# A change to a kernel

A Trainium2 kernel in raw Bass. Each change is traced through the code before it is run; then its result is given, and at the end why.

## The inputs

From the reference program:

~~~python
kernel_name = 'mk_conv_attn_hybrid_d2_conv_nhwc256_r2_813df9'
~~~

The reference program's inputs, by name, type and shape:

~~~text
x: float32 [2, 32, 32, 128]
L0_conv_qkv_w: float32 [128, 384]
L0_conv_qkv_b: float32 [384]
L0_conv_rpb: float32 [8, 13, 13]
L0_conv_proj_w: float32 [128, 128]
L0_conv_proj_b: float32 [128]
L0_conv_g1_w: float32 [128, 32]
L0_conv_g1_b: float32 [32]
L0_conv_g2_w: float32 [32, 1]
L0_conv_g2_b: float32 [1]
L0_conv_ln_g: float32 [128]
L0_conv_ln_b: float32 [128]
L1_attn_Wt: float32 [128, 32]
L1_attn_Wx: float32 [128, 32]
L1_attn_bh: float32 [32]
L1_attn_Wa: float32 [32, 1]
L1_attn_ba: float32 [1]
L1_ffn_gate_w: float32 [128, 8]
L1_ffn_gate_b: float32 [8]
L1_ffn_w1: float32 [8, 128, 512]
L1_ffn_b1: float32 [8, 512]
L1_ffn_w2: float32 [8, 512, 128]
L1_ffn_b2: float32 [8, 128]
~~~

## The kernel

This version passes the check below. Parts that the changes do not touch are left out, as marked.

~~~python
from contextlib import ExitStack
import numpy as np
import concourse.bass as bass
from concourse import mybir
F32 = mybir.dt.float32
I32 = mybir.dt.int32
U32 = mybir.dt.uint32
ALU = mybir.AluOpType
ACT = mybir.ActivationFunctionType
AX = mybir.AxisListType.X
P = 128
B, HT, WD, C = 2, 32, 32, 128
NT = B * HT * WD
L = HT * WD
ROWS = P // WD
NB = NT // P
# ... lines 17 to 21 left out
NG = 4
TOP, INNER, BOTTOM = range(3)
KEY_ROWS = (ROWS + HALO, ROWS + 2 * HALO, ROWS + HALO)
HW = WD // 2
HQ = P // 2
KW_COLS = HW + HALO
STRIP = HT * KW_COLS
KEYS = tuple(rows * KW_COLS for rows in KEY_ROWS)
KMAX = KEYS[INNER]
# ... lines 31 to 37 left out
RS = 16
BS = RS // 2
# ... lines 40 to 42 left out
QPG = P // U
# ... lines 44 to 53 left out
HL = L // 2
# ... lines 55 to 58 left out
_COLS = [("wqe", C), ("wqo", C), ("wk", C), ("wv", C), ("g1w", GH), ("bqe", 1), ("bqo", 1), ("bk", 1), ("bg1", 1),
         ("g2w", NG), ("g2b", 1), ("bv", C), ("ident", P),
         ("proj", 2 * C), ("sel", NG),
         ("lng", C), ("lnb", C), ("wt", U), ("wx4", P), ("wa", 2 * U), ("gate", NE), ("gateb", NE),
# ... lines 63 to 81 left out
    n, half = divmod(k, 2)
    row, rows = (0, 1) if n == 0 else (HT - 1, 1) if n == BPI else (ROWS * n - HALO, ROWS + 2)
# ... lines 84 to 104 left out
def rsqrt_estimate(nc, link, y, half, w):
    link(nc.vector.tensor_scalar(w.bitcast(I32), half.bitcast(I32), 1, None, ALU.arith_shift_right))
    link(nc.vector.tensor_scalar(y.bitcast(I32), w.bitcast(I32), -1.0, float(0x5F3759DF - (1 << 22) - (1 << 31)),
                                 ALU.mult, ALU.add))
# ... lines 109 to 115 left out
def rsqrt_one(nc, link, y, half, w):
    link(nc.vector.tensor_scalar(w.bitcast(I32), half.bitcast(I32), 1, None, ALU.arith_shift_right))
    link(nc.vector.tensor_scalar(y.bitcast(I32), w.bitcast(I32), -1.0, float(0x5F3759DF - (1 << 22) - (1 << 31)), ALU.mult, ALU.add))
# ... lines 119 to 121 left out
BEGIN = dict(zip(range(RS, NR), [2, 4] + [6 + 3 * k for k in range(12)] + [42, 44]))
# ... lines 123 to 128 left out
        self.block, self.half, self.first, self.units = block, half, first, units
        self.last = first + units - 1
# ... lines 131 to 171 left out
def round_at(t, step):
    return next((rho for rho in range(RS, NR) if step(rho) == t), None)
def block_at(t, step):
    return next((j for j in range(BS, NB) if step(j) == t), None)
def turn_at(t):
    return next(((rho, c) for rho in range(RS, NR) for c in range(CHUNKS)
# ... lines 178 to 184 left out
def turn_uses(t):
    n = sum(r < t for r in ROWS_STEPS)
    n += sum(turn_step(rho, c) < t for rho in range(RS, NR) for c in range(CHUNKS))
    return n + sum(phase_step(p, 2 + half) < t for p in range(NB) for half in range(2))
def sixth_writes(t):
    n = sum(values_step(rho) < t for rho in range(RS, NR))
    return n + sum(phase_step(p, 5) < t for p in range(NB))
def sixth_reads(t):
    n = sum(values_step(2 * j + 1) < t for j in range(BS, NB))
    return n + sum(phase_step(p, 5) < t for p in range(NB))
def misc_uses(t):
    n = sum((sums_step(j) < t) + (spread_step(j) < t) + (project_step(j) < t) for j in range(BS, NB))
    return n + sum(phase_step(p, k) < t for p in range(NB) for k in (8, 9, 10))
def program(nc, cst_d, xT_d, x_d, top_d, inner_d, bottom_d, w1_d, w2_d, b2_d, count_d, xbuf_d, out_d):
    with ExitStack() as ctx:
# ... lines 200 to 204 left out
        def c_(name, lo=0, hi=None):
            a, b = CST[name]
            return cst[:, a + lo:(a + hi if hi is not None else b)]
        xT = sb("xT", [P, 2 * B * STRIP])
# ... lines 209 to 220 left out
        def key_columns(frm, half):
            return bank(frm).rearrange("p (r w) -> p r w", w=WD)[:, :, first_col(half):first_col(half) + KW_COLS]
# ... lines 223 to 239 left out
        size = max(btab_cols + 3 * NG * KMAX + 2 * CHUNKS * NG * P, 2 * NE * FF + TILES * C + 2 * PLACED * P)
# ... lines 241 to 245 left out
        prob = [back[:, o + i * NG * KMAX:o + (i + 1) * NG * KMAX].rearrange("p (g k) -> p g k", g=NG)
                for i in range(3)]
        o += 3 * NG * KMAX
        pts = [back[:, o + i * CHUNKS * NG * P:o + (i + 1) * CHUNKS * NG * P].rearrange("p (c k) -> p c k", c=CHUNKS)
# ... lines 250 to 260 left out
        ots = [sb(f"ots{i}", [P, 2 * P]) for i in range(2)]
        otn = [sb(f"otn{i}", [P, 2 * P]) for i in range(2)]
        mn = [sb(f"mn{i}", [P, NG]) for i in range(3)]
# ... lines 264 to 267 left out
        k4 = sb("k4", [P, NT])
# ... lines 269 to 301 left out
        ps = ctx.enter_context(nc.psum_tensor("ps", [P, 8 * 512], F32))
        def bank(i, lo=0, hi=512):
            return ps[:, 512 * i + lo:512 * i + hi]
# ... lines 305 to 310 left out
        q_ready, k_ready, v_ready, g1_ready = sem("q_ready"), sem("k_ready"), sem("v_ready"), sem("g1_ready")
        gz_done, gt_ready = sem("gz_done"), sem("gt_ready")
        s_done, n_ready, p_ready, pt_done = sem("s_done"), sem("n_ready"), sem("p_ready"), sem("pt_done")
        ptd_ready, pta_ready, pv_done = sem("ptd_ready"), sem("pta_ready"), sem("pv_done")
        ots_ready, z_done, rz_ready, zt_done = sem("ots_ready"), sem("z_done"), sem("rz_ready"), sem("zt_done")
        otn_ready, proj_done, y_ready = sem("otn_ready"), sem("proj_done"), sem("y_ready")
# ... lines 317 to 320 left out
        ln_scale, ln_rows, ln_last = sem("ln_scale"), sem("ln_rows"), sem("ln_last")
        t_ready = [sem(f"t_ready{i}") for i in range(4)]
        tT_done, tT_ready = sem("tT_done"), sem("tT_ready")
        k4_done, k4_ready, q4_done, q4_ready = sem("k4_done"), sem("k4_ready"), sem("q4_done"), sem("q4_ready")
# ... lines 325 to 340 left out
        rows_8, rows_12, rows_14, rows_15 = (project_step(j) + 1 for j in (11, 13, 14, 15))
        SCALES = (0, 0, rows_8 + 1, rows_12, rows_14, rows_15, rows_15 + 2)
# ... lines 343 to 369 left out
        def _(sp):
            sp.dma_start(cst[:, 0:CST_FIRST], cst_d[:, 0:CST_FIRST]).then_inc(ld_cst, 16)
            def load_strips(i):
                img, lo = i // 2 * 2 * STRIP, i % 2 * STRIP // 2
                to, frm = (t[:, img:img + 2 * STRIP].rearrange("p (s k) -> p s k", s=2)[:, :, lo:lo + STRIP // 2]
                           for t in (xT, xT_d))
                sp.dma_start(to, frm).then_inc(ld_xT[i], 16)
# ... lines 377 to 400 left out
            def fetch(to, lo, hi, c0, c1, done):
                src = xbuf_d[lo * P:hi * P, c0:c1].rearrange("(n p) c -> p n c", p=P)
                sp.dma_start(to[:, lo:hi, :], src).then_inc(done, 16)
# ... lines 404 to 417 left out
        def _(pool):
# ... lines 419 to 426 left out
            def turns(lo, hi):
                y, half, w = lny[:, lo:hi], lnh[:, lo:hi], lnw[:, lo:hi]
                for _ in range(3):
                    chain(nc.gpsimd.tensor_tensor(w, y, half, ALU.mult))
                    chain(nc.gpsimd.tensor_tensor(w, w, y, ALU.mult))
                    chain(nc.gpsimd.tensor_scalar(w, w, -1.5, 1.0, ALU.add, ALU.mult))
                    chain(nc.gpsimd.tensor_tensor(y, w, y, ALU.mult))
                chain.end()
            def scale_rows(n, lo, hi, plain=False):
                pool.wait_ge(ln_scale, n)
                if plain:
                    turns(lo, hi)
                for j in range(lo, hi):
                    last = nc.gpsimd.tensor_scalar(y_all[:, j, :], y_all[:, j, :], mvs[:, j, 0:1], lny[:, j:j + 1],
                                                   ALU.subtract, ALU.mult)
                chain(last)
                chain.end()
            def weigh_rows(name, op, lo, hi, done=False):
                rows = y_all[:, lo:hi, :]
                last = nc.gpsimd.tensor_tensor(rows, rows, c_(name)[:, None, :].broadcast_to([P, hi - lo, C]), op)
                if done:
                    last.then_inc(ln_rows, 1)
                else:
                    chain(last)
                    chain.end()
            def normal_rows(n, lo, hi, plain=False):
                pool.wait_ge(ln_last, n)
                if plain:
                    turns(lo, hi)
                for j in range(lo, hi):
                    last = nc.gpsimd.tensor_scalar(x_all[:, j, :], y_all[:, j, :], mvs[:, j, 0:1], lny[:, j:j + 1],
# ... lines 458 to 468 stand in the diff
                img = GROUPS[GROUP_AT[u]].block // BPI
                if u >= DEPTH:
                    pool.wait_ge(h_used, u - DEPTH + 1)
                if u in KEYS_NEEDED:
                    pool.wait_ge(k4_ready, KEYS_NEEDED[u])
                    pool.wait_ge(q4_ready, KEYS_NEEDED[u])
                for n, (at, k0, keys, m, _, _) in enumerate(tiles_of_unit(u)):
                    lo, hi = pool_part(u, n)
                    if lo < hi and n < own_tiles(u):
                        last = nc.gpsimd.tensor_scalar(ring[u % DEPTH][:, at + lo:at + hi],
                                                       k4[:, img * L + k0 + lo:img * L + k0 + hi], q4[:, m:m + 1],
                                                       1.0, ALU.add, ALU.mult)
# ... lines 481 to 486 left out
            def scatter(i):
# ... lines 488 to 491 left out
                    pool.wait_ge(xn_ready, NB)
                    pool.wait_ge(ld_xe[0], 16)
                nc.gpsimd.indirect_dma_start(xbuf_d, bass.IndirectOffsetOnAxis(ap=slots[i % 2][:, :], axis=0),
                                             rec[i % 2][:, :], None, bounds_check=NE * CAP - 1,
# ... lines 496 to 502 stand in the diff
                if p is not None:
                    scatter(p)
                for u in sums_at(t):
                    key_query_sums(u)
                p = query_block(t, 6)
# ... lines 508 to 535 stand in the diff
                pool.wait_ge(prb_ready, min(q, 2) + 1)
                for k in range(5 * q, 5 * q + 5):
                    last = nc.gpsimd.tensor_scalar(b2w[:, k, :], b2w[:, k, :], prb[:, k:k + 1], 1.0, ALU.mult, ALU.mult)
                last.then_inc(b2w_ready, 1)
            def send(k):
# ... lines 541 to 556 left out
        def _(pe):
# ... lines 558 to 561 left out
            def own_tokens(i, half):
                at = i // 2 * 2 * STRIP + half * STRIP + i % 2 * STRIP // 2
                off = half * HW - first_col(half)
                return xT[:, at:at + STRIP // 2].rearrange("p (r w) -> p r w", w=KW_COLS)[:, :, off:off + HW]
            def query_key_rows(w, i, to, done):
                for half in range(2):
                    out = (bank(to).rearrange("p (r w) -> p r w", w=WD)[:, :, half * HW:(half + 1) * HW] if w == "wk" else
                           bank(to, half * 256, (half + 1) * 256).rearrange("p (r w) -> p r w", w=HW))
                    last = nc.tensor.matmul(out, c_(w), own_tokens(i, half), start=True, stop=True)
                last.then_inc(done, 1)
# ... lines 572 to 576 left out
            def value_rows(group, to):
                img, first = group // VGROUPS, group % VGROUPS * 4
                for n in range(min(4, VB - first)):
                    row, rows, half = value_window(first + n)
                    at = (2 * img + half) * STRIP + row * KW_COLS
                    last = nc.tensor.matmul(bank(to, n * C, (n + 1) * C)[0:rows * KW_COLS, :],
                                            xT[:, at:at + rows * KW_COLS], c_("wv"), start=True, stop=True)
                return last
            def gate_rows(to):
                for i in range(4):
                    pe.wait_ge(ld_xT[i], 16)
                    for half in range(2):
                        out = bank(to)[i * GH:(i + 1) * GH, :].rearrange("p (r w) -> p r w", w=WD)
                        last = nc.tensor.matmul(out[:, :, half * HW:(half + 1) * HW], c_("g1w"), own_tokens(i, half),
                                                start=True, stop=True)
                last.then_inc(g1_done, 1)
            def gate_sums(to):
                pe.wait_ge(g1_ready, 1)
                for k in range(4):
# ... lines 596 to 602 stand in the diff
                dims = slice(g * HP, (g + 1) * HP)
# ... lines 604 to 617 stand in the diff
                for g in range(2 * pair, 2 * pair + 2):
                    last = score(rho, g, 2 + g % 2)
                last.then_inc(pair_done, 1)
            def turn_chunk(rho, c, to):
                lo, hi = chunk_keys(rho // 2, c)
                for g in range(NG):
                    last = nc.tensor.transpose(bank(to, g * P, (g + 1) * P)[0:hi - lo, :], prob[rho % 3][:, g, lo:hi],
                                               c_("ident"))
                return last
            def turn_probs(rho, c):
                j, r = divmod(rho, 2)
                if c == 0:
                    pe.wait_ge(p_ready, NG * (rho + 1))
# ... lines 631 to 633 left out
            def turn_probs_late(rho, c):
                if c == 0:
                    pe.wait_ge(p_ready, NG * (rho + 1))
# ... lines 637 to 639 left out
            def value_products(rho):
                j, r = divmod(rho, 2)
                out = bank(6, r * P, (r + 1) * P).rearrange("p (r w) -> p r w", w=WD)
                for half in range(2):
                    for c in range(CHUNKS):
                        lo, hi = chunk_keys(j, c)
                        for g in range(NG):
                            at = g * P + half * HQ
                            last = nc.tensor.matmul(out[g * HP:(g + 1) * HP, :, half * HW:(half + 1) * HW],
                                                    vals[0:hi - lo, value_block(j, c, half), 2 * g + r, :],
                                                    pts[r][0:hi - lo, c, at:at + HQ].rearrange("p (r w) -> p r w", w=HW),
                                                    start=(c == 0), stop=(c == CHUNKS - 1))
                return last
            def values(rho):
                pe.wait_ge(ptd_ready, rho + 1)
                pe.wait_ge(pta_ready, rho + 1)
                if rho < RPI:
                    pe.wait_ge(v_ready, values_needed(rho // 2))
                if rho % 2 == 0 and rho:
                    pe.wait_ge(ots_ready, rho // 2)
                value_products(rho).then_inc(pv_done, 1)
            def values_late(t, rho):
                if rho == RS:
                    pe.wait_ge(ots_ready, BS)
# ... lines 664 to 668 left out
            def head_sums(j):
                for r in range(2):
                    last = nc.tensor.matmul(bank(7, r * NG, (r + 1) * NG), ots[j % 2][:, r * P:(r + 1) * P],
                                            c_("sel"), start=True, stop=True)
                return last
            def sums(j):
                pe.wait_ge(ots_ready, j + 1)
                if j:
                    pe.wait_ge(y_ready, j)
                    if 2 * j + 1 in VALUES_AT:
                        pe.wait_ge(v_ready, 4 + VALUES_AT.index(2 * j + 1))
                else:
                    pe.wait_ge(ld_rest, 16)
                    pe.wait_ge(gt_ready, 1)
                head_sums(j).then_inc(z_done, 1)
# ... lines 684 to 688 left out
            def sums_late(t, j):
                pe.wait_ge(sixth_read, sixth_reads(values_step(2 * j + 1)) + 1)
                if j == BS:
                    pe.wait_ge(y_ready, BS)
# ... lines 693 to 710 left out
                return last
            def project(j):
                pe.wait_ge(otn_ready, j + 1)
                project_heads(j).then_inc(proj_done, 1)
            def project_late(t, j):
# ... lines 716 to 722 stand in the diff
            def key_half(half, to):
                pe.wait_ge(tT_ready, half + 1)
                nc.tensor.matmul(bank(to), c_("wx4"), xT[:, half * 512:(half + 1) * 512],
                                 start=True, stop=True).then_inc(k4_done, 1)
            def query_columns(half, to):
                pe.wait_ge(tT_ready, half + 1)
                by4 = xT[:, half * HL:(half + 1) * HL].rearrange("p (m g) -> p g m", g=QPG)
                for g in range(QPG):
                    last = nc.tensor.matmul(bank(to, 0, P)[g * U:(g + 1) * U, :], c_("wt"), by4[:, g, :],
                                            start=True, stop=True)
                last.then_inc(q4_done, 1)
# ... lines 734 to 743 left out
            pe.wait_ge(pads_ready, 1)
            for rho in range(RS):
                if rho + 1 < RS:
                    scores(rho + 1)
                if rho >= 3 and rho % 2:
# ... lines 749 to 760 stand in the diff
                if rho == 0:
                    pe.wait_ge(v_ready, 2)
                    gate_rows(7)
                if rho == 1:
                    gate_sums(7)
# ... lines 766 to 776 stand in the diff
            query_key_rows("wqo", 2, 4, q_done)
            project(BS - 1)
            pe.wait_ge(ptd_ready, RS)
            query_key_rows("wk", 2, 5, k_done)
            def energies(t, half):
# ... lines 782 to 790 left out
                for at, _, keys, _, row, c in (tiles if keys_whole(t) else tiles[half * QPG:(half + 1) * QPG]):
                    to, at = (half, at + half * HL) if keys_whole(t) else (n % 2, at)
                    last = nc.tensor.matmul(bank(to)[c * U:(c + 1) * U, :],
# ... lines 794 to 807 left out
            def turn_main(p, half):
# ... lines 809 to 814 left out
                to = 5 if p == NB - 1 and half else 4
                for k in range(4):
                    last = nc.tensor.transpose(bank(to, k * P, (k + 1) * P),
                                               pm[:, (4 * half + k) * P:(4 * half + k + 1) * P], c_("ident"))
                last.then_inc(turn_done if to == 4 else last_turned, 1)
# ... lines 820 to 846 left out
            def keep_clock(n, to):
                for _ in range(n):
                    nc.tensor.matmul(bank(to, 0, P), c_("ident"), c_("tri"), start=True, stop=True)
# ... lines 850 to 854 left out
            for t in range(END):
                if t == 1:
                    keep_clock(16, 6)
                if t == KEYS_1 + 1:
                    pe.wait_ge(q_ready, 6)
                    turn_tokens(1, 3)
                    pe.wait_ge(k4_ready, 1)
                    query_columns(1, 2)
                    pe.wait_ge(k_ready, 3)
                    key_half(1, 5)
# ... lines 865 to 880 left out
                if t == ENTRY:
                    pe.wait_ge(n_ready, NG * (RPI + 3))
                    query_key_rows("wqe", 3, 2, q_done)
                    query_key_rows("wqo", 3, 3, q_done)
                if t == ENTRY + 3:
                    pe.wait_ge(n_ready, NG * (RPI + 4))
# ... lines 887 to 900 left out
                if t == TOKENS_2:
                    pe.wait_ge(n_ready, NG * NR)
                    turn_tokens(2, 3)
                if t == KEYS_2:
                    key_half(2, 2)
                    query_columns(2, 3)
# ... lines 907 to 909 left out
                if t == rows_15 + 4:
                    query_columns(3, 3)
                if t == rows_15 + 5:
                    pe.wait_ge(q4_ready, 4)
                    key_half(3, 3)
# ... lines 915 to 989 left out
        def _(act):
            act.wait_ge(small_ready, 1)
            def query_rows(img, i, r, frm):
                act.wait_ge(q_done, 4 * img + 2 * i + r + 1)
                nc.scalar.activation(q_par[r][:, i * 512:(i + 1) * 512], bank(frm), ACT.Identity,
                                     bias=sbq[:, r:r + 1], scale=SCALE).then_inc(q_ready, 1)
            def soften(rho, gs):
                j, r = divmod(rho, 2)
                n = KEYS[kind_of(j)]
                for g in gs:
                    act.wait_ge(n_ready, NG * rho + g + 1)
                    p = prob[rho % 3][:, g, 0:n]
                    nc.scalar.activation(p, p, ACT.Exp, bias=mn[rho % 3][:, g:g + 1],
                                         scale=-1.0).then_inc(p_ready, 1)
            def turned(rho):
                act.wait_ge(pt_done, CHUNKS * rho + 1)
                if rho >= 2:
                    act.wait_ge(pv_done, rho - 1)
                n = chunk_keys(rho // 2, 0)[1]
                nc.scalar.activation(pts[rho % 2][0:n, 0, :], bank(4)[0:n, :], ACT.Copy).then_inc(pta_ready, 1)
            def heads_out(j):
                act.wait_ge(pv_done, 2 * j + 2)
                if j >= 2:
                    act.wait_ge(otn_ready, j - 1)
                nc.scalar.activation(ots[j % 2][:, :], bank(6, 0, 2 * P), ACT.Copy).then_inc(ots_ready, 1)
            def tokens_out(half, frm):
                act.wait_ge(tT_done, half + 1)
                nc.scalar.activation(xT[:, half * 512:(half + 1) * 512], bank(frm), ACT.Copy).then_inc(tT_ready, 1)
            def keys_out(half, frm):
                act.wait_ge(k4_done, half + 1)
                nc.scalar.activation(k4[:, half * 512:(half + 1) * 512], bank(frm), ACT.Copy).then_inc(k4_ready, 1)
# ... lines 1021 to 1023 left out
            soften(0, range(NG))
            for rho in range(RS):
                if rho >= 2 and rho % 2 == 0:
                    heads_out((rho - 2) // 2)
                if rho + 1 < RS:
                    soften(rho + 1, (0, 1))
                turned(rho)
                if rho + 1 < RS:
                    soften(rho + 1, (2, 3))
                if rho == RS - 2:
                    tokens_out(0, 0)
                if rho == 0:
                    act.wait_ge(g1_done, 1)
                    nc.scalar.activation(g1, bank(7), ACT.Relu, bias=c_("bg1")).then_inc(g1_ready, 1)
                if rho == 1:
                    act.wait_ge(gz_done, 1)
                    nc.scalar.activation(gt[:, :].rearrange("p (g k) -> p k g", g=NG),
                                         bank(7, 0, NB).rearrange("p (k g) -> p k g", g=NG), ACT.Tanh,
# ... lines 1042 to 1048 stand in the diff
                    known = 1 if t < NEW_KEYS[1] else 2
                    act.wait_ge(k4_ready, known)
                    act.wait_ge(q4_ready, known)
                    if t >= DEPTH:
                        act.wait_ge(h_used, t - DEPTH + 1)
                    for at, k0, keys, m, _, _ in tiles[own:]:
                        last = nc.scalar.activation(ring[t % DEPTH][:, at:at + keys], k4[:, k0:k0 + keys], ACT.Tanh,
                                                    bias=q4[:, m:m + 1])
                if own:
                    to = tiles[own][0] if own < len(tiles) else QPG * L
# ... lines 1059 to 1066 left out
                    last = nc.scalar.activation(ring[t % DEPTH][:, 0:to], ring[t % DEPTH][:, 0:to], ACT.Tanh)
# ... lines 1068 to 1136 left out
        def _(dve):
# ... lines 1138 to 1143 left out
            def key_rows(i, frm):
                dve.wait_ge(k_done, i + 1)
                for half in range(2):
                    last = nc.vector.tensor_scalar(key_strip(half, i % 2), key_columns(frm, half), c_("bk"), None, ALU.add)
                last.then_inc(k_ready, 1)
            def query_rows(i, r, frm):
                dve.wait_ge(q_done, 2 * i + r + 1)
                at = i % 2 * 512
                nc.vector.tensor_scalar(q_par[r][:, at:at + 512], bank(frm), SCALE, sbq[:, r:r + 1], ALU.mult,
                                        ALU.add).then_inc(q_ready, 1)
            def value_rows(group, frm):
# ... lines 1155 to 1157 left out
                if first == 0:
                    nc.vector.tensor_tensor(vals[0:KW_COLS, 0:2, :, 0:HD],
                                            bank(frm, 0, 2 * C)[0:KW_COLS, :].rearrange("p (n h d) -> p n h d", n=2, h=NH),
                                            c_("bv").rearrange("p (h d) -> p h d", h=NH)[0:KW_COLS, None, :, :].broadcast_to(
                                                [KW_COLS, 2, NH, HD]), ALU.add)
                    first, n = 2, 2
                lo = first % 4
                return nc.vector.tensor_tensor(vals[0:keys, first:first + n, :, 0:HD],
                                               bank(frm, lo * C, (lo + n) * C)[0:keys, :].rearrange(
# ... lines 1167 to 1173 stand in the diff
                if g == 0 and 3 <= rho < RS + 3:
# ... lines 1175 to 1188 stand in the diff
                    bias_score(rho, g, 2 + g % 2)
            def turned(rho):
                dve.wait_ge(pt_done, CHUNKS * rho + 2)
                if rho >= 2:
                    dve.wait_ge(pv_done, rho - 1)
                lo, hi = chunk_keys(rho // 2, 1)
                nc.vector.tensor_copy(pts[rho % 2][0:hi - lo, 1, :], bank(5)[0:hi - lo, :]).then_inc(ptd_ready, 1)
            def turned_late(rho, c):
                dve.wait_ge(turn_done, probs_before(rho, c) + 1)
                if rho < RS + 2:
                    dve.wait_ge(pv_done, rho - 1)
# ... lines 1200 to 1220 left out
            def scale_heads(j):
                return nc.vector.tensor_tensor(otn[j % 2][:, :], ots[j % 2][:, :], bank(7, P, 3 * P), ALU.mult)
            def scaled(j):
                dve.wait_ge(zt_done, j + 1)
                dve.wait_ge(ots_ready, j + 1)
                if j >= 2:
                    dve.wait_ge(proj_done, j - 1)
                scale_heads(j).then_inc(otn_ready, 1)
# ... lines 1229 to 1231 left out
            def gate_heads(j):
                return nc.vector.scalar_tensor_tensor(y_all[:, j, :], bank(7, 3 * P, 4 * P), gate[:, j:j + 1], x_all[:, j, :],
                                                      ALU.mult, ALU.add)
            def gated(j):
                dve.wait_ge(proj_done, j + 1)
                gate_heads(j).then_inc(y_ready, 1)
# ... lines 1238 to 1240 left out
            def heads_out_late(t, j):
                dve.wait_ge(sixth_done, sixth_writes(t + 1))
                nc.vector.tensor_copy(ots[j % 2][:, :], bank(6, 0, 2 * P)).then_inc(sixth_read, 1)
            def row_stats(lo, hi):
                for j in range(lo, hi):
                    last = nc.vector.bn_stats(bns[:, j, :], y_all[:, j, :])
                link(last)
                for j in range(lo, hi):
                    last = nc.vector.bn_aggr(mvs[:, j, :], bns[:, j, :])
                link(last)
                link.end()
            def scale(lo, hi, half, w):
                a = slice(lo, hi)
                link(nc.vector.tensor_scalar(half, mvs[:, a, 1], 1e-5, 0.5, ALU.add, ALU.mult))
# ... lines 1255 to 1257 left out
            def estimate(lo, hi):
                a = slice(lo, hi)
                link(nc.vector.tensor_scalar(lnh[:, a], mvs[:, a, 1], 1e-5, 0.5, ALU.add, ALU.mult))
                rsqrt_estimate(nc, link, lny[:, a], lnh[:, a], lnw[:, a])
# ... lines 1262 to 1266 left out
            def normal_rows(to, lo, hi):
                for j in range(lo, hi):
                    last = nc.vector.tensor_scalar(to[:, j, :], y_all[:, j, :], mvs[:, j, 0:1], lny[:, j:j + 1],
                                                   ALU.subtract, ALU.mult)
                link(last)
                link.end()
            def weigh_rows(lo, hi):
                rows = y_all[:, lo:hi, :]
# ... lines 1275 to 1280 stand in the diff
            value_rows(0, 6)
            dve.wait_ge(ld_top, 16)
            bias_scores(0)
            dve.wait_ge(v_done, 2)
            value_rows(1, 7)
            dve.wait_ge(v_done, 3)
            value_rows(2, 6)
            for rho in range(RS):
                j = (rho - 2) // 2
                if rho + 1 < RS:
# ... lines 1291 to 1295 left out
                if rho == 2:
                    dve.wait_ge(gt_ready, 1)
                    link(nc.vector.tensor_scalar(gate[:, :], gt[:, :], 0.5, 0.5, ALU.mult, ALU.add))
                    dve.wait_ge(ld_rest, 16)
                    link(nc.vector.tensor_scalar(osum[:, :], c_("limit"), 0.5 + CAP, 1.0 / P, ALU.subtract, ALU.mult))
                    link.end()
                    dve.wait_ge(ld_x, 16)
                if rho >= 2 and rho % 2 == 0:
# ... lines 1304 to 1309 stand in the diff
                    dve.wait_ge(v_done, k + 1)
# ... lines 1311 to 1329 stand in the diff
                    dve.wait_ge(y_ready, 6)
                    row_stats(4, 6)
                    estimate(4, 6)
                    dve.sem_inc(ln_scale, 1)
                    link.end()
            def key_query_sums(u):
                if u >= DEPTH:
                    dve.wait_ge(h_used, u - DEPTH + 1)
                if u in KEYS_NEEDED:
                    dve.wait_ge(k4_ready, KEYS_NEEDED[u])
                    dve.wait_ge(q4_ready, KEYS_NEEDED[u])
                base = 2 * 512 if u >= T // 2 else 4 * 512
                for n, (at, k0, keys, m, _, _) in enumerate(tiles_of_unit(u)):
                    lo = pool_part(u, n)[1]
                    if lo < keys and n < own_tiles(u):
                        last = nc.vector.tensor_scalar(ring[u % DEPTH][:, at + lo:at + keys],
                                                       ps[:, base + k0 + lo:base + k0 + keys], q4[:, m:m + 1], None, ALU.add)
                last.then_inc(dve_sums, 1)
            def least(n):
# ... lines 1349 to 1351 left out
                if g.half == 0:
                    k = p % BPI
                    nc.vector.tensor_tensor_reduce(out=pmh[:, k, :], in0=bank(n % 2), in1=c_("ba").broadcast_to([P, HL]),
                                                   scale=-1.0, scalar=3e38, op0=ALU.add, op1=ALU.min,
# ... lines 1356 to 1359 left out
                if g.half == 1:
                    link(nc.vector.tensor_tensor_reduce(out=pm[:, HL:L], in0=bank(n % 2), in1=c_("ba").broadcast_to([P, HL]),
                                                        scale=-1.0, scalar=3e38, op0=ALU.add, op1=ALU.min,
# ... lines 1363 to 1367 left out
                nc.vector.tensor_tensor_reduce(out=pm[:, :], in0=ps[:, 0:L], in1=c_("ba").broadcast_to([P, L]),
                                               scale=-1.0, scalar=3e38, op0=ALU.add, op1=ALU.min,
# ... lines 1370 to 1376 left out
            def attended(t, p):
# ... lines 1378 to 1385 left out
                link(nc.vector.scalar_tensor_tensor(r[:, C:2 * C], bank(6, 2 * P, 2 * P + C), rzm[:, :], y_all[:, p, :],
                                                    ALU.mult, ALU.add))
# ... lines 1388 to 1394 left out
                link(nc.vector.tensor_scalar(sv[:, :], mv[:, 1:2], 1e-5, 0.5, ALU.add, ALU.mult))
# ... lines 1396 to 1405 left out
            def route(t, p):
                dve.wait_ge(misc_done, misc_uses(t + 1))
                lg, oha = bank(7, 64, 64 + NE), bank(7, 72, 72 + NE)
                if p < NB - 1:
                    link(nc.vector.tensor_tensor_reduce(out=lg, in0=bank(7, NH, NH + NE), in1=c_("gateb"), scale=1.0,
                                                        scalar=-3e38, op0=ALU.add, op1=ALU.max, accum_out=mx[:, :]))
                else:
                    link(nc.vector.scalar_tensor_tensor(lg, bank(7, NH, NH + NE), sy[:, :], c_("gateb"), ALU.mult, ALU.add))
# ... lines 1414 to 1421 left out
            def slotted(t, p):
# ... lines 1423 to 1427 left out
                link(nc.vector.scalar_tensor_tensor(past, over[:, :], NOWHERE, cum, ALU.mult, ALU.add))
                link(nc.vector.tensor_tensor_reduce(out=past, in0=past, in1=oh[:, :], scale=1.0, scalar=0.0,
                                                    op0=ALU.mult, op1=ALU.add, accum_out=slot[:, :]))
                link(nc.vector.tensor_scalar(slots[p % 2][:, :], slot[:, :], -1.0, None, ALU.add))
                dve.sem_inc(slot_ready, 1)
                if p == NB - 1:
                    dve.wait_ge(ld_count, 16)
                    for i in range(2):
                        a = slice(3 * i * P, 3 * i * P + (3 - i) * P)
                        nc.vector.tensor_scalar(place[:, a], count[:, a], slot[:, :], None,
                                                ALU.is_equal).then_inc(place_ready, 1)
# ... lines 1439 to 1456 stand in the diff
            scale_late(0, 4, 8)
            dve.sem_inc(ln_last, 1)
            link.end()
            normal_rows(y_all, 6, 8)
            weigh_rows(6, 8)
            row_stats(6, 8)
            scale_late(0, 6, 8)
            link.end()
            normal_rows(x_all, 6, 8)
            dve.sem_inc(t_ready[1], 1)
            for t in range(KEYS_1, END):
# ... lines 1468 to 1471 left out
                if t == KEYS_1:
                    tokens_out(1, 3)
                    dve.wait_ge(q4_done, 2)
                    nc.vector.tensor_scalar(q4[:, P:2 * P], bank(2, 0, P), c_("bh"), None, ALU.add).then_inc(q4_ready, 1)
                    keys_out(1, 5)
                if t == TOKENS_2:
                    tokens_out(2, 3)
                if t == KEYS_2:
                    keys_out(2, 2)
                    dve.wait_ge(q4_done, 3)
                    nc.vector.tensor_scalar(q4[:, 2 * P:3 * P], bank(3, 0, P), c_("bh"), None, ALU.add).then_inc(q4_ready, 1)
                if t == rows_15 + 3:
                    tokens_out(3, 3)
                if t == rows_15 + 4:
                    dve.wait_ge(q4_done, 4)
                    nc.vector.tensor_scalar(q4[:, 3 * P:4 * P], bank(3, 0, P), c_("bh"), None, ALU.add).then_inc(q4_ready, 1)
                if t == rows_15 + 5:
                    keys_out(3, 3)
# ... lines 1490 to 1504 left out
                if t in ROWS_STEPS:
                    dve.wait_ge(turn_done, turn_uses(t) + 1)
                    dve.wait_ge(pv_done, RPI)
# ... lines 1508 to 1539 left out
                if t == rows_8:
                    dve.wait_ge(misc_read, misc_uses(t))
                    row_stats(8, 12)
                if t == rows_8 + 1:
                    scale_late(t, 8, 12)
                    dve.sem_inc(ln_scale, 1)
# ... lines 1546 to 1552 stand in the diff
                    dve.sem_inc(ln_scale, 1)
# ... lines 1554 to 1560 stand in the diff
                    dve.sem_inc(ln_scale, 1)
# ... lines 1562 to 1575 stand in the diff
                    normal_rows(x_all, 15, NB)
                    dve.sem_inc(t_ready[3], 1)
            def weights(i):
                lo, hi = PARTS[i]
                dve.wait_ge(ld_xr[i], 16)
                nc.vector.tensor_copy(dest[:, lo:hi], xr[:, lo:hi, C + NE]).then_inc(dest_ready, 1)
                dve.wait_ge(ge_ready, i + 1)
                link(nc.vector.tensor_reduce(zg[:, lo:hi], lge[:, lo:hi, :], AX, ALU.add))
# ... lines 1584 to 1586 left out
            def slots_out(e):
# ... lines 1588 to 1590 left out
                for group in groups:
                    for k in group:
                        dve.wait_ge(w2_done, group[-1] + 1)
                        nc.vector.scalar_tensor_tensor(ye[:, k, :], slot_bank(k), prb[:, k:k + 1], b2w[:, k, :],
                                                       ALU.mult, ALU.add).then_inc(ye_ready, 1)
# ... lines 1596 to 1602 left out
                    nc.vector.tensor_tensor(y, fill[:, 0:n, :], xr[:, group[0]:group[0] + n, 0:C],
                                            ALU.add).then_inc(y_out, n)
# ... lines 1605 to 1610 left out
def _layouts(i):
# ... lines 1612 to 1617 left out
    proj = np.zeros((NG, HP, 2, C), f)
    proj[:, :HD] = a["L0_conv_proj_w"].reshape(NG, 2, HD, C).transpose(0, 2, 1, 3)
    proj[0, HD, 0] = a["L0_conv_proj_b"]
    sel = np.zeros((NG, HP, NG), f)
    sel[np.arange(NG), HD, np.arange(NG)] = 1.0
# ... lines 1623 to 1627 left out
    g2 = np.zeros((NG, GH, NG), f)
    g2[np.arange(NG), :, np.arange(NG)] = a["L0_conv_g2_w"].reshape(1, GH)
    parts = {
        "wqe": heads(qkv[:, :C], 0), "wqo": heads(qkv[:, :C], 1), "wk": qkv[:, C:2 * C], "wv": qkv[:, 2 * C:],
        "g1w": a["L0_conv_g1_w"], "bqe": col(heads(qb[None, :C], 0)), "bqo": col(heads(qb[None, :C], 1)),
        "bk": col(qb[C:2 * C]), "bv": rows(qb[2 * C:]), "ident": np.eye(P, dtype=f), "bg1": col(np.tile(a["L0_conv_g1_b"], NG)),
        "g2w": g2.reshape(P, NG), "g2b": rows(a["L0_conv_g2_b"]), "proj": proj.reshape(P, 2 * C),
        "sel": sel.reshape(P, NG), "lng": rows(a["L0_conv_ln_g"]),
        "lnb": rows(a["L0_conv_ln_b"]), "wt": a["L1_attn_Wt"], "wx4": np.tile(a["L1_attn_Wx"], (1, QPG)),
# ... lines 1637 to 1663 left out
    return {
        "cst": cst, "xT": np.concatenate(strips, axis=1), "x": np.ascontiguousarray(x),
# ... lines 1666 to 1682 left out
~~~

## The check

Each version is built for the chip and then run in the instruction-level simulator with its race detector on. The run must end, and the outputs must be finite and agree with the reference within bounds. A version can fail by a data race, a semaphore race, a deadlock, NaN or inf, wrong values, a read of memory that it has not written, or a refusal by the build. The simulator fills memory that was never written with NaN and refuses most reads of bytes that still belong to an earlier tile. The race detector takes semaphore waits and drains, with what follows from them, as order. Queue order serves between TensorE's matmuls and transposes, except in the row-tile case below; on another engine it does not order a compute instruction's write after an earlier compute instruction's read, whatever the distance. It also counts as data races, when nothing orders them, two engines on one PSUM bank and 32-partition quadrant, reads included; two matmuls from different row tiles of one tiling mode into one bank and quadrant; and two Pool instructions in which different Q7 cores both read or both write the same 16 partitions, the cores being counted from each operand's start partition. A wait on an engine's compute instruction covers its earlier compute instructions. Most reads of SBUF or PSUM bytes last written under another tensor's name are refused, padding included.

## Change 1, to the kernel above

~~~diff
--- before.py
+++ after.py
@@ -458,11 +458,12 @@
                                                    ALU.subtract, ALU.mult)
                 last.then_inc(t_ready[lo // 4], 1)
             pool.wait_ge(ld_rest, 16)
-            scale_rows(1, 0, 4, plain=True)
-            weigh_rows("lng", ALU.mult, 0, 4)
-            weigh_rows("lnb", ALU.add, 0, 4, done=True)
-            normal_rows(1, 0, 4, plain=True)
-            scale_rows(2, 4, 6, plain=True)
+            for n in range(2):
+                scale_rows(n + 1, 2 * n, 2 * n + 2, plain=True)
+                weigh_rows("lng", ALU.mult, 2 * n, 2 * n + 2)
+                weigh_rows("lnb", ALU.add, 2 * n, 2 * n + 2, done=True)
+                normal_rows(n + 1, 2 * n, 2 * n + 2, plain=True)
+            scale_rows(3, 4, 6, plain=True)
             weigh_rows("lng", ALU.mult, 4, 6)
             weigh_rows("lnb", ALU.add, 4, 6, done=True)
             def key_query_sums(u):
@@ -496,7 +497,7 @@
                                              oob_is_err=False).then_inc(scattered[i % 2], 16)
             key_query_sums(1)
             key_query_sums(2)
-            normal_rows(2, 4, 6)
+            normal_rows(3, 4, 6)
             key_query_sums(3)
             for t in range(KEYS_1, END):
                 p = query_block(t, 12)
@@ -508,28 +509,28 @@
                 if p is not None:
                     normed(p)
                 if rows_8 + 2 <= t < rows_8 + 6:
-                    scale_rows(3, t - rows_8 + 6, t - rows_8 + 7)
+                    scale_rows(4, t - rows_8 + 6, t - rows_8 + 7)
                 if t == rows_8 + 6:
                     weigh_rows("lng", ALU.mult, 8, 12)
                 if t == rows_8 + 7:
                     weigh_rows("lnb", ALU.add, 8, 12, done=True)
                 if rows_12 < t <= rows_12 + 4:
-                    normal_rows(3, t - rows_12 + 7, t - rows_12 + 8)
+                    normal_rows(4, t - rows_12 + 7, t - rows_12 + 8)
                 if rows_12 < t <= rows_12 + 2:
-                    scale_rows(4, t - rows_12 + 11, t - rows_12 + 12)
+                    scale_rows(5, t - rows_12 + 11, t - rows_12 + 12)
                 if t == rows_12 + 3:
                     weigh_rows("lng", ALU.mult, 12, 14)
                 if t == rows_12 + 4:
                     weigh_rows("lnb", ALU.add, 12, 14, done=True)
                 if t == rows_14 + 1:
-                    scale_rows(5, 14, 15)
+                    scale_rows(6, 14, 15)
                     weigh_rows("lng", ALU.mult, 14, 15)
                     weigh_rows("lnb", ALU.add, 14, 15, done=True)
                 if rows_14 + 2 <= t < rows_14 + 4:
-                    normal_rows(4, t - rows_14 + 10, t - rows_14 + 11)
+                    normal_rows(5, t - rows_14 + 10, t - rows_14 + 11)
                 if t == rows_15 + 1:
-                    normal_rows(5, 14, 15)
-                    scale_rows(6, 15, NB)
+                    normal_rows(6, 14, 15)
+                    scale_rows(7, 15, NB)
                     weigh_rows("lng", ALU.mult, 15, NB)
                     weigh_rows("lnb", ALU.add, 15, NB, done=True)
             def weighted_bias(q):
@@ -596,7 +597,7 @@
                     last = nc.tensor.matmul(bank(to, k * NG, (k + 1) * NG), g1[:, k * P:(k + 1) * P], c_("g2w"),
                                             start=True, stop=True)
                 last.then_inc(gz_done, 1)
-            def score(rho, g, to):
+            def score(rho, g, to, off=0):
                 j, r = divmod(rho, 2)
                 img, at = divmod(j, BPI)
                 n = KEYS[kind_of(j)]
@@ -604,14 +605,14 @@
                 for half in range(2):
                     q0 = at // 4 * 512 + half * 256 + at % 4 * HQ
                     k0 = half * STRIP + first_row(j) * KW_COLS
-                    last = nc.tensor.matmul(bank(to, 0, n)[half * HQ:(half + 1) * HQ, :],
+                    last = nc.tensor.matmul(bank(to, off, off + n)[half * HQ:(half + 1) * HQ, :],
                                             q_par[r][dims, q0:q0 + HQ], kT[dims, k0:k0 + n], start=True, stop=True)
                 return last
             def scores(rho):
-                if rho:
-                    pe.wait_ge(n_ready, NG * rho)
+                if rho >= 2:
+                    pe.wait_ge(n_ready, NG * (rho - 1))
                 for g in range(NG):
-                    last = score(rho, g, g)
+                    last = score(rho, g, 2 * (rho % 2) + g // 2, g % 2 * KMAX)
                 last.then_inc(s_done, 1)
             def score_pair(rho, pair):
                 pe.wait_ge(n_ready, NG * rho + 2 * pair)
@@ -716,7 +717,7 @@
                 misc_free(t)
                 project_heads(j).then_inc(misc_done, 1)
             def turn_tokens(half, to):
-                pe.wait_ge(t_ready[half], (1, 2, 4, 4)[half])
+                pe.wait_ge(t_ready[half], (2, 2, 4, 4)[half])
                 for k in range(4):
                     last = nc.tensor.transpose(bank(to, k * P, (k + 1) * P), x_all[:, 4 * half + k, :], c_("ident"))
                 last.then_inc(tT_done, 1)
@@ -749,12 +750,15 @@
                     project((rho - 3) // 2)
                 if rho:
                     values(rho - 1)
+                if rho == RS - 1:
+                    query_columns(0, 1)
+                    key_half(0, 0)
                 turn_probs(rho, 0)
                 if rho >= 2 and rho % 2 == 0:
                     sums((rho - 2) // 2)
                 turn_probs(rho, 1)
                 if rho == RS - 2:
-                    pe.wait_ge(n_ready, NG * (RS - 1) + 1)
+                    pe.wait_ge(n_ready, NG * (RS - 1))
                     turn_tokens(0, 0)
                 if rho >= 2 and rho % 2 == 0:
                     spread((rho - 2) // 2)
@@ -766,11 +770,9 @@
                 if rho in VALUES_AT:
                     pe.wait_ge(y_ready, (rho - 1) // 2)
                     value_rows(3 + VALUES_AT.index(rho), 7).then_inc(v_done, 1)
+            values(RS - 1)
+            sums(BS - 1)
             pe.wait_ge(n_ready, NG * RS)
-            query_columns(0, 1)
-            values(RS - 1)
-            key_half(0, 2)
-            sums(BS - 1)
             query_key_rows("wqe", 2, 3, q_done)
             spread(BS - 1)
             pe.wait_ge(pta_ready, RS)
@@ -1042,7 +1044,6 @@
                                          bias=hg2b[:, :], scale=0.5).then_inc(gt_ready, 1)
             act.wait_ge(q4_done, 1)
             nc.scalar.activation(q4[:, 0:P], bank(1, 0, P), ACT.Identity, bias=c_("bh")).then_inc(q4_ready, 1)
-            heads_out(BS - 1)
             def hidden_units(t):
                 tiles, own = tiles_of_unit(t), own_tiles(t)
                 if own < len(tiles):
@@ -1167,7 +1168,7 @@
                                                    "p (n h d) -> p n h d", n=n, h=NH),
                                                c_("bv").rearrange("p (h d) -> p h d", h=NH)[0:keys, None, :, :].broadcast_to(
                                                    [keys, n, NH, HD]), ALU.add).then_inc(v_ready, 1)
-            def bias_score(rho, g, frm):
+            def bias_score(rho, g, frm, off=0):
                 j, r = divmod(rho, 2)
                 kind = kind_of(j)
                 n = KEYS[kind]
@@ -1175,14 +1176,14 @@
                     dve.wait_ge(pt_done, CHUNKS * (rho - 2))
                 if g == 0 and rho >= RS + 3:
                     dve.wait_ge(turn_done, probs_before(rho - 3, CHUNKS - 1) + 1)
-                nc.vector.tensor_tensor_reduce(out=prob[rho % 3][:, g, 0:n], in0=bank(frm, 0, n),
+                nc.vector.tensor_tensor_reduce(out=prob[rho % 3][:, g, 0:n], in0=bank(frm, off, off + n),
                                                in1=btab[kind][:, 2 * g + r, :], scale=-1.0, scalar=3e38,
                                                op0=ALU.add, op1=ALU.min,
                                                accum_out=mn[rho % 3][:, g:g + 1]).then_inc(n_ready, 1)
             def bias_scores(rho):
                 dve.wait_ge(s_done, rho + 1)
                 for g in range(NG):
-                    bias_score(rho, g, g)
+                    bias_score(rho, g, 2 * (rho % 2) + g // 2, g % 2 * KMAX)
             def bias_pair(rho, pair):
                 dve.wait_ge(pair_done, 2 * (rho - RS) + pair + 1)
                 for g in range(2 * pair, 2 * pair + 2):
@@ -1275,6 +1276,12 @@
                 link(nc.vector.tensor_tensor(rows, rows, c_("lng")[:, None, :].broadcast_to([P, hi - lo, C]), ALU.mult))
                 link(nc.vector.tensor_tensor(rows, rows, c_("lnb")[:, None, :].broadcast_to([P, hi - lo, C]), ALU.add))
                 link.end()
+            def tokens_out(half, frm):
+                dve.wait_ge(tT_done, half + 1)
+                nc.vector.tensor_copy(xT[:, half * 512:(half + 1) * 512], bank(frm)).then_inc(tT_ready, 1)
+            def keys_out(half, frm):
+                dve.wait_ge(k4_done, half + 1)
+                nc.vector.tensor_copy(k4[:, half * 512:(half + 1) * 512], bank(frm)).then_inc(k4_ready, 1)
             key_rows(0, 2)
             key_rows(1, 5)
             dve.wait_ge(v_done, 1)
@@ -1304,6 +1311,8 @@
                     inverse(j)
                 if rho >= 3 and rho % 2:
                     gated((rho - 3) // 2)
+                if rho == RS - 1:
+                    keys_out(0, 0)
                 turned(rho)
                 if rho in VALUES_AT:
                     k = 3 + VALUES_AT.index(rho)
@@ -1311,19 +1320,18 @@
                     value_rows(k, 7)
                 if rho >= 2 and rho % 2 == 0:
                     scaled(j)
-                if rho == 8:
-                    dve.wait_ge(y_ready, 3)
-                    row_stats(0, 3)
-                if rho == 9:
-                    dve.wait_ge(y_ready, 4)
-                    row_stats(3, 4)
-                    estimate(0, 4)
+                if rho in (5, 9):
+                    lo = (rho - 5) // 2
+                    dve.wait_ge(y_ready, lo + 2)
+                    row_stats(lo, lo + 2)
+                    estimate(lo, lo + 2)
                     dve.sem_inc(ln_scale, 1)
                     link.end()
-                if rho == 12:
-                    dve.wait_ge(ln_rows, 1)
-                    row_stats(0, 4)
-                    estimate(0, 4)
+                if rho in (8, 12):
+                    lo = (rho - 8) // 2
+                    dve.wait_ge(ln_rows, lo // 2 + 1)
+                    row_stats(lo, lo + 2)
+                    estimate(lo, lo + 2)
                     dve.sem_inc(ln_last, 1)
                     link.end()
                 if rho == 13:
@@ -1439,18 +1447,13 @@
                 link(nc.vector.scalar_tensor_tensor(osum[:, :], oha, ohw[:, :], osum[:, :], ALU.is_equal, ALU.add))
                 dve.sem_inc(misc_read, 1)
                 link.end()
-            def tokens_out(half, frm):
-                dve.wait_ge(tT_done, half + 1)
-                nc.vector.tensor_copy(xT[:, half * 512:(half + 1) * 512], bank(frm)).then_inc(tT_ready, 1)
-            def keys_out(half, frm):
-                dve.wait_ge(k4_done, half + 1)
-                nc.vector.tensor_copy(k4[:, half * 512:(half + 1) * 512], bank(frm)).then_inc(k4_ready, 1)
-            keys_out(0, 2)
+            dve.wait_ge(pv_done, 2 * BS)
+            nc.vector.tensor_copy(ots[(BS - 1) % 2][:, :], bank(6, 0, 2 * P)).then_inc(ots_ready, 1)
             inverse(BS - 1)
-            dve.wait_ge(ln_rows, 2)
+            scaled(BS - 1)
+            dve.wait_ge(ln_rows, 3)
             dve.wait_ge(y_ready, 7)
             row_stats(4, 7)
-            scaled(BS - 1)
             gated(BS - 1)
             dve.wait_ge(y_ready, BS)
             row_stats(7, 8)
@@ -1546,7 +1549,7 @@
                     link.end()
                 if t == rows_12:
                     dve.wait_ge(misc_read, misc_uses(t))
-                    dve.wait_ge(ln_rows, 3)
+                    dve.wait_ge(ln_rows, 4)
                     row_stats(8, 14)
                     scale_late(t, 8, 14)
                     dve.sem_inc(ln_last, 1)
@@ -1554,7 +1557,7 @@
                     link.end()
                 if t == rows_14:
                     dve.wait_ge(misc_read, misc_uses(t))
-                    dve.wait_ge(ln_rows, 4)
+                    dve.wait_ge(ln_rows, 5)
                     row_stats(12, 15)
                     scale_late(t, 12, 15)
                     dve.sem_inc(ln_last, 1)
@@ -1562,14 +1565,14 @@
                     link.end()
                 if t == rows_15:
                     dve.wait_ge(misc_read, misc_uses(t))
-                    dve.wait_ge(ln_rows, 5)
+                    dve.wait_ge(ln_rows, 6)
                     row_stats(14, NB)
                     scale_late(t, 14, NB)
                     dve.sem_inc(ln_last, 1)
                     dve.sem_inc(ln_scale, 1)
                     link.end()
                 if t == rows_15 + 2:
-                    dve.wait_ge(ln_rows, 6)
+                    dve.wait_ge(ln_rows, 7)
                     row_stats(15, NB)
                     scale_late(t, 15, NB)
                     link.end()
~~~

### Trace

1. The diff, hunk by hunk.
 - Pool prologue: the block of rows 0-4 becomes two passes of two rows; `ln_scale`, `ln_rows`, `ln_last` targets shift by one; `t_ready[0]` is incremented twice.
 - Later Pool `scale_rows` and `normal_rows` targets go up by one.
 - `score` gains `off`; `scores` writes bank `2 * (rho % 2) + g // 2` at column `g % 2 * KMAX`, and its wait becomes `NG * (rho - 1)` from rho 2.
 - `turn_tokens` waits for `t_ready[0]` at 2.
 - PE: `query_columns(0, 1)` and `key_half(0, 0)` move into trip 15; the wait before `turn_tokens(0, 0)` changes; `values(RS - 1)` and `sums(BS - 1)` move ahead of the `n_ready` wait.
 - ACT loses `heads_out(BS - 1)`.
 - DVE: `bias_scores` reads the new banks and offsets; `tokens_out` and `keys_out` move up; `keys_out(0, 0)` runs in trip 15; statistics move to trips 5, 8, 9 and 12; DVE copies bank 6 into `ots[1]` itself; the `ln_rows` targets go up by one.

2. Pool and DVE norm counts. `ln_scale` now rises at rho 5 (rows 0-2), rho 9 (2-4), rho 13 (4-6), then `rows_8 + 1`, `rows_12`, `rows_14`, `rows_15`, giving 1 to 7. Pool waits 1, 2, 3, then 4, 5, 6, 7. `ln_rows` rises for rows 0-2, 2-4, 4-6, 8-12, 12-14, 14, 15, again 1 to 7, and DVE waits 1, 2 (rho 8, 12), 3, 4, 5, 6, 7. `ln_last` rises at rho 8, rho 12, after `scale_late(0, 4, 8)`, then three more; Pool waits 1 to 6. All agree. The tuple `SCALES` has users in lines left out, so nothing is claimed of it.

3. Can the prologue deadlock? At rho 5 DVE waits `y_ready` 2. In rho 5 it has already called `gated((5 - 3) // 2)`, which is `gated(1)`, the second increment. At rho 9 it waits for 4 and `gated(3)` has just run. At rho 8 it waits `ln_rows` 1, which Pool gives after `ln_scale` 1 from rho 5. At rho 12 it waits for 2, which Pool gives after `normal_rows(1, 0, 2)` and `ln_scale` 2 from rho 9. No cycle among the printed lines. `t_ready[0]` gets `lo // 4` = 0 for lo 0 and lo 2, so 2 is right.

4. Reuse of the score banks. Even rho use banks 0 and 1, odd rho banks 2 and 3. `scores(2)` waits `n_ready` 4, the reads of rho 0; `scores(15)` waits 56, the reads of rho 0 to 13. So a bank pair is rewritten only after its reader two trips back. `turn_tokens(0, 0)` in trip 14 waits for 60, which includes rho 14, the last even one, so bank 0 is free. `query_columns(0, 1)` in trip 15 follows that wait. `key_half(0, 0)` waits `tT_ready` 1, after ACT's copy out of bank 0. These close.

5. Size of a shared bank. `value_window` gives one row at n = 0 and the next window from `ROWS * n - HALO` at n = 1; the single row 0 meets it only if 4 - HALO = 1, so HALO is 3. Then KW_COLS = 19 and KMAX = 10 * 19 = 190. Offsets 0 and 190 end at 190 and 380, below 512 fp32. The two regions fit the bank and do not overlap. Each score matmul carries `start=True, stop=True`, so cleared written-bits lose no partial sum.

6. Who writes that bank, and from which part of the array? `sel = np.zeros((NG, HP, NG), f)` is reshaped to `(P, NG)`, so NG * HP = 128 and HP = 32. In `score`, `dims = slice(g * HP, (g + 1) * HP)` selects both operands `q_par[r][dims, ...]` and `kT[dims, ...]`. Hence g = 0 contracts over partitions 0-31 and g = 1 over 32-63. The output is `[half * HQ:(half + 1) * HQ, :]` with HQ = 64, quadrants 0-1 for half 0 and 2-3 for half 1. The Trainium skill (TensorE: Matmul & The Clock Gate) says that the row of the tile follows from where the operands start, and that such tiles run concurrently. So g = 0 and g = 1 are different row tiles of one mode, 32 rows by 64 columns.

7. Does the change put two row tiles into one bank? For rho = 0 the bank is `2 * 0 + g // 2`: g = 0 bank 0 columns 0 on, g = 1 bank 0 column 190 on, g = 2 and g = 3 bank 1. The issue order is g0 half 0 (bank 0, quadrants 0-1), g0 half 1 (quadrants 2-3), g1 half 0 (bank 0, quadrants 0-1), g1 half 1. For rho = 7 the same happens in banks 2 and 3, and for rho = 15 again. Before, `score(rho, g, g)` gave each row tile its own bank.

8. Does anything order g0 half 0 before g1 half 0? The loop `for g in range(NG): last = score(...)` holds no wait; the only wait is ahead of the loop, and `last.then_inc(s_done, 1)` comes after all eight matmuls. Queue order is what remains, and the check withholds it across row tiles. Disjoint columns do not help: the Trainium skill (PSUM) says that different row tiles may not access one bank at the same time, that software must synchronise them, and that two such writes into one bank and quadrant raise a collision. `score_pair`, by contrast, uses banks `2 + g % 2` with an `n_ready` wait between the pairs. The suspicion stands, already for `scores(0)`.

9. The remaining moved parts. DVE's copy into `ots[1]` follows `pv_done` 16; the earlier reader `scale_heads(5)` is covered since `project(5)` waits `otn_ready` 6 before `values(15)` on PE. `ots_ready` 8 comes after DVE's own wait for 7 in `scaled(6)`. `sums(BS - 1)` waits for 8, and DVE makes it from `pv_done` alone, so there is no cycle. `keys_out(0, 0)` needs `k4_done` 1, which PE issues after `tT_ready` 1 and before the trip-15 probability turns; ACT runs `tokens_out(0, 0)` in trip 14. All of these are met. `query_key_rows("wqe", 2, 3, ...)` waits for 64 and so for the last bank 3 read.

10. Weighing. The semaphore counts, the bank reuse between trips and the moved evacuations close. The unordered pair in step 8 occurs in every `scores(rho)`, from the first one, on every schedule. Values would likely be right in a sequential simulation, so the expected first failure is the race detector's report of row tiles g0 and g1 in one PSUM bank and quadrant.

Verdict before the run: it fails with a data race (chance of passing: 5 in 100).

### Result

The version failed with a data race.

~~~text
PsumBankConflict: PSUM bank conflict (core 0): PE WRITE(ps) and the earlier PE WRITE(ps) both use PSUM bank 0, partitions 0-31, and nothing orders them: the earlier instruction is PE instruction #27 and engine PE is only synchronized with PE instructions through #20. PSUM collision: two Tensor Engine matmuls from different row tiles (stationary operands at SBUF partitions 0 and 32, tiling mode 32x64) write the same PSUM bank quadrant (partitions 0-63 and 0-63) without ordering. The PE array runs different row tiles of one tiling mode concurrently; on trn2 this is NRT error 1004 (PSUM_COLLISION) at 4 or more fp32 columns per matmul and silently wrong sums at 1-2 columns.
Prior Instruction I-1143 :  PE Matmult wait:S[k_ready]>=1 out=[dt.float32@ps_set:[[4096, 64], [1, 133]]] in=[dt.float32@conv_set+2048:[[7872, 32], [1, 133]], dt.float32@conv_set:[[7872, 32], [1, 64]]] start_tensor_calc=True stop_tensor_calc=True tile_size=(32, 64) tile_position=(0, 0) 
Current Instruction I-1145 :  PE Matmult out=[dt.float32@ps_set+190:[[4096, 64], [1, 133]]] in=[dt.float32@conv_set+253952:[[7872, 32], [1, 133]], dt.float32@conv_set+251904:[[7872, 32], [1, 64]]] start_tensor_calc=True stop_tensor_calc=True tile_size=(32, 64) tile_position=(32, 0) 
~~~

## Trying a fix

Steps 6 to 8 already found it. Prior I-1143 is g = 0, half 0, row tile 0, at `ps_set` offset 0; current I-1145 is g = 1, half 0, row tile 32, at offset 190 (KMAX). Both write bank 0, partitions 0-63. The repair must order row tiles sharing a bank while keeping alternating bank pairs.

~~~diff
--- before.py
+++ after.py
@@ -312,4 +312,5 @@
         gz_done, gt_ready = sem("gz_done"), sem("gt_ready")
         s_done, n_ready, p_ready, pt_done = sem("s_done"), sem("n_ready"), sem("p_ready"), sem("pt_done")
+        even_scores = sem("even_scores")
         ptd_ready, pta_ready, pv_done = sem("ptd_ready"), sem("pta_ready"), sem("pv_done")
         ots_ready, z_done, rz_ready, zt_done = sem("ots_ready"), sem("z_done"), sem("rz_ready"), sem("zt_done")
@@ -612,5 +613,9 @@
                 if rho >= 2:
                     pe.wait_ge(n_ready, NG * (rho - 1))
-                for g in range(NG):
+                for g in (0, 2):
+                    last = score(rho, g, 2 * (rho % 2) + g // 2, g % 2 * KMAX)
+                last.then_inc(even_scores, 1)
+                pe.wait_ge(even_scores, rho + 1)
+                for g in (1, 3):
                     last = score(rho, g, 2 * (rho % 2) + g // 2, g % 2 * KMAX)
                 last.then_inc(s_done, 1)
~~~

Heads 0 and 2 use separate banks; heads 1 and 3 start after a completion wait covering both. `s_done` still counts once per rho on the final matmul, and every `even_scores` increment precedes its wait, so no deadlock arises. One more semaphore must fit. The main risk is a hidden second fault: `scores(1)` now runs without an `n_ready` wait, its query readiness resting on left-out lines, and `SCALES` has unseen users. A pass is more likely than not. Chance of passing: 72 in 100.

The patched version passed the check.

The pass confirms that the wait on `even_scores` orders g = 0 before g = 1 and g = 2 before g = 3 in their shared banks; the patched version was not run on a chip. The patch cures the fault and keeps both bank pairs. It gives up overlap between those row tiles, and g = 1 also waits for g = 2, which lies in another bank. `score_pair` already has a wait between its pairs.

## Why change 1 failed

The deciding rule is stated by the message and by the Trainium skill's PSUM page: different row tiles of one tiling mode may not write one bank and quadrant unordered, whatever their columns. Before the change one bank per g protected these lines. A chip would be harmed: the message gives error 1004 at 4 or more fp32 columns per matmul, and these write 133. No chip run is shown.

The trace in hindsight. The forecast before the first run was right. Steps 6 to 8 decided it. HALO and HP stand in left-out lines; steps 5 and 6 derived them from printed code, and the message confirms both: 133 columns is (4 + 3) * 19, the second output starts at +190, and the tile is 32 rows high. Step 2 left `SCALES` open, its users not being printed; the patched version passes with that tuple and the renumbered semaphores untouched, so neither fails this check. It also keeps the bank pairs of step 4 and the moved parts of step 9. The patch's forecast named the early `scores(1)` and its query readiness as a risk, and the run shows no fault there. Where it writes heads 0 and 2, and heads 1 and 3, the numbers are values of `g`; the index `2 * g + r` into `vals` gives the head. Step 10's remark on values is not tested, since no version with the unordered pair ran to its end.

To carry over. When matmuls are packed into a shared PSUM bank, compare the start partitions of their operands: different row tiles of one tiling mode writing one bank and quadrant need a wait or an explicit drain between them, or separate banks, even at disjoint columns.
